# A change to a kernel

A Trainium2 kernel in raw Bass. Each change is traced through the code before it is run; then its result is given, and at the end why.

## The inputs

From the reference program:

~~~python
kernel_name = 'mk_recurrent_d2_jaxref_r8_fd8f37'
~~~

The reference program's inputs, by name, type and shape:

~~~text
L0_attn_x: float32 [4, 512, 512]
L0_attn_wq: float32 [512, 512]
L0_attn_wk: float32 [512, 128]
L0_attn_wv: float32 [512, 128]
L0_attn_wo: float32 [512, 512]
L0_ffn_W_gate: float32 [512, 8]
L0_ffn_b_gate: float32 [8]
L0_ffn_W_e: float32 [8, 512, 512]
L0_ffn_b_e: float32 [8, 512]
L1_attn_Lambda_ri: float32 [64, 2]
L1_attn_p_ri: float32 [64, 2]
L1_attn_q_ri: float32 [64, 2]
L1_attn_Vc_ri: float32 [64, 64, 2]
L1_attn_Ct_ri: float32 [1, 64, 2]
L1_attn_Bp: float32 [64, 1]
L1_attn_D: float32 [1]
L1_attn_log_step: float32 [1]
L1_ffn_weight: float32 [512, 512]
L1_ffn_weight_scale_inv: float32 [4, 4]
L1_ffn_bias: float32 [512]
~~~

## The kernel

This version passes the check below. Parts that the changes do not touch are left out, as marked.

~~~python
from contextlib import ExitStack
import numpy as np
import concourse.bass as bass
from concourse import mybir
from concourse.alu_op_type import AluOpType as ALU
ACT = mybir.ActivationFunctionType
AX = mybir.AxisListType
F32 = mybir.dt.float32
BF16 = mybir.dt.bfloat16
U32 = mybir.dt.uint32
F32R = mybir.dt.float32r
I32 = mybir.dt.int32
P = 128
NB, S, D = 4, 512, 512
KB = D // P
TPB = S // P
NT = NB * TPB
H, HD, KV = 32, 16, 8
R = H // KV
E, TOPK = 8, 2
NS = 64
MT = NT * TOPK + E - 1
MPB = -(-MT // NB)
EPS = 1e-5
NEG = -1.0e30
VW = 32
KVG = 2 * KV * HD + E
NQK = KB + 1
HALF = R // 2
BLOCKS = [(j, t) for j in range(TPB) for t in range(j, TPB)]
PAIRED = [((0, 0), (0, 1)), ((0, 2), (0, 3)), ((2, 2), (2, 3)), ((1, 1), (3, 3)), ((1, 2), (1, 3))]
# ... lines 32 to 41 stand in the diff
    token_tile = 0
    for kind in PLAN:
        units.append((kind, tile if kind == "x" else token_tile))
        tile, token_tile = tile + (kind == "x"), token_tile + (kind == "o")
    assert tile == MT
    work, at = {}, 0
    for b in range(NB):
        for h, counts in enumerate(QUARTERS[b]):
            for gap, n in enumerate(counts):
                work[b, h, gap] = [(*divmod(q, KB),) for q in range(at, at + n)]
                at += n
    assert at == KB * len(units)
    return units, work
UNITS, WORK = schedule()
def times_of(k):
    return {UNITS[n][1]: GAPS * (b * KV + h) + gap for (b, h, gap), quarters in WORK.items() for n, q in quarters
            if q == k and UNITS[n][0] == "x"}
def ended(b, h, *gaps):
    return [UNITS[n] for gap in gaps for n, k in WORK[b, h, gap] if k == KB - 1]
# ... lines 61 to 67 stand in the diff
    return at
TURNS = turns()
def rows_plan():
    gathered, stored, loaded = {}, {}, {}
# ... lines 72 to 77 stand in the diff
        stored.setdefault(divmod(q, 2), []).append(m)
        gathered.setdefault((q // 2, 0) if q > 1 and q % 2 else (max(q // 2 - 1, 0), 2), []).append(m)
    return gathered, stored, loaded
GATHERED, STORED, LOADED = rows_plan()
COLS = {}
_at = 0
for _name, _n in (("ident", P), ("half", 1), ("eps", 1), ("minus", 1), ("mask", S), ("tri", P), ("cos", TPB * 8), ("sin", TPB * 8), ("s4", 16),
                  ("lower", E * E), ("i128", NT), ("i128m", MT + 1), ("tile", MT), ("iota", P), ("tilenum", TOPK * NT), ("part", 1), ("sel", E), ("less", 1)):
    COLS[_name] = (_at, _at + _n)
    _at += _n
NCONST = _at
NFIRST = COLS["minus"][1]
def constants():
    c = np.zeros((P, NCONST), np.float32)
    def put(name, a):
        c[:, COLS[name][0]:COLS[name][1]] = np.asarray(a, np.float32).reshape(-1, COLS[name][1] - COLS[name][0])
    p = np.arange(P)
    put("ident", np.eye(P))
    put("mask", np.where(np.arange(S)[None, :] - (S - P) > p[:, None], NEG, 0.0))
    put("tri", p[:, None] < p[None, :])
    freq = (np.float32(1.0) / np.float32(10000.0) ** (np.arange(0, HD, 2, dtype=np.float32) / np.float32(HD))).astype(np.float32)
    angle = (np.arange(S, dtype=np.float32)[:, None] * freq[None, :]).astype(np.float32).astype(np.float64)
    put("cos", np.cos(angle).reshape(TPB, P, 8).transpose(1, 0, 2).reshape(P, -1))
    put("sin", np.sin(angle).reshape(TPB, P, 8).transpose(1, 0, 2).reshape(P, -1))
    theta = 2 * np.pi * np.arange(D) / D
    s4 = np.stack([1 - np.cos(theta), np.sin(theta), (1 + np.cos(theta)) / 2, -np.sin(theta) / 2])
    put("s4", s4.reshape(4, KB, P).transpose(2, 0, 1).reshape(P, -1))
    put("lower", (np.arange(E)[None, :] < np.arange(E)[:, None]).reshape(1, -1))
    put("i128", P * np.arange(NT)[None, :])
    put("tile", np.arange(MT)[None, :])
    put("i128m", P * np.arange(MT + 1)[None, :])
    put("iota", (p % KB * 32 + p // KB)[None, :])
    put("tilenum", np.arange(TOPK * NT)[None, :] % NT)
    put("part", p)
    put("half", -0.5)
    put("eps", EPS)
    put("minus", -1.0)
    put("less", -1.0 * (p // 8 % 8 == 1))
    put("sel", np.arange(E)[None, :] == p[:, None] % 32)
    ang = 2 * np.pi * ((np.arange(D)[:, None] * np.arange(D)[None, :]) % D) / D
    dft = np.stack([np.cos(ang), -np.sin(ang)]) / D
    return c, dft.astype(np.float32)
def due(n):
    return not isinstance(n, int) or n > 0
def nth(b, u):
    return b * (TPB // 2) + u // 2 + 1
def alone(e):
    e.nop(nofuse=True)
def aligned(address):
    return (address + 31) // 32 * 32
class Steps:
    def __init__(self):
        self.base, self.k, self.loop, self.per, self.start = 0, 0, None, 0, 0
    def one(self):
        self.k += 1
        return 1
    def count(self):
        n = self.base + self.k
        assert n > 0
        return n if self.loop is None else (self.loop - self.start) * self.per + n
    def enter(self, loop, per, start=1):
        self.close()
        self.loop, self.per, self.start = loop, per, start
    def leave(self, start, end):
        assert self.k == self.per, (self.k, self.per)
        self.base += self.per * (end - start)
        self.loop, self.k = None, 0
    def close(self):
        self.base += self.k
        self.k = 0
def build(nc, x_d, wq_d, wk_d, wv_d, wo_d, wg_d, bg_d, we_d, be_d, lam_d, p_d, q_d, vct_d, ct_d, bp_d, dd_d,
          step_d, wft_d, sc_d, bf_d, const_d, dft_d, out_d):
    ctx = ExitStack()
    with ctx:
        def sb(name, shape, dt=F32):
            return ctx.enter_context(nc.sbuf_tensor(name, shape, dt))
        def ps(name, shape, dt=F32):
            return ctx.enter_context(nc.psum_tensor(name, shape, dt))
        def sem(name):
            return ctx.enter_context(nc.semaphore(name))
# ... lines 158 to 191 left out
        slots = sb("slots", [P, TOPK, NT], U32)
# ... lines 193 to 253 left out
        cut = KB * D
# ... lines 255 to 287 left out
        first, second = picks[:, 0], picks[:, 1]
# ... lines 289 to 354 left out
        def dve_a(e, st):
# ... lines 356 to 360 left out
            def ranks(b, piece):
# ... lines 362 to 383 left out
                if piece == 3:
                    e.wait_ge(dve_steps, st.count())
                    f, s = first[:, of_all, :], second[:, of_all, :]
# ... lines 387 to 408 left out
            def rotate(b, u, name, last=None):
# ... lines 410 to 412 left out
                for i, table in enumerate(("cos", "sin")):
                    o4 = rt[:, u % 2, i, off:off + w].rearrange("p (h c d) -> p h c d", h=heads, c=2)
                    tab = const(table)[:, u * 8:u * 8 + 8].unsqueeze(1).unsqueeze(1)
                    if last is not None and i == 1:
                        e.wait_ge(dve_steps, st.count())
                        v.tensor_tensor(o4, x4, tab.to_broadcast([P, heads, 2, 8]), ALU.mult).then_inc(last, 1)
# ... lines 419 to 888 left out
        def dve_slots(e, st):
# ... lines 890 to 911 left out
            v.tensor_copy(slots[:, :, :], slot_f).then_inc(dve_steps, st.one())
            e.wait_ge(dve_steps, st.count())
            v.tensor_scalar(slot_r, slots[:, :, :], P - 1, None, ALU.bitwise_and).then_inc(dve_steps, st.one())
# ... lines 915 to 1062 left out
        def load_stack(e, b, h):
# ... lines 1064 to 1076 left out
            keys, queries, loaded = kt[:, h // 2 % 2, h % 2], qt[:, h // 2 % 2, h % 2], b_ld[h % 4]
            k_rows = qk_d[b][:, D + HD * h:D + HD * (h + 1), :]
            q_rows = qk_d[b][:, R * HD * h:R * HD * (h + 1), :].rearrange("c (s i r) t -> c s i (r t)", s=2, r=HALF)
            for s in range(2):
                for piece, (of_q, of_k) in enumerate(((0, 0), (0, 1), (1, 0))):
                    at = 64 * s + HD * piece
                    if b or h > 1:
                        e.dma_start(keys[at:at + HD].bitcast(F32), k_rows[of_k]).then_inc(loaded, 16)
                    e.dma_start(queries[at:at + HD].bitcast(F32).rearrange("i r t -> i (r t)"), q_rows[of_q, s]).then_inc(loaded, 16)
# ... lines 1086 to 1125 left out
            def next_gather(b, h, slot):
                for m in GATHERED.get((b * NG + h, slot), ()):
                    gather(m)
            values(0)
            for b in range(NB):
                go(b)
            st.close()
        QUERIES_OF = ((3,), (3,), (2, 0), (2, 0), (1, 1))
        LOWEST = -3.0e38
        def first_half(b, h, n):
            return (n + (b * NG + h < 2)) % 2, n // 2
        def turned_at(b, h):
            return bank[(0, 1)[h] if b * NG + h < 2 else 4][:, 0:P]
        def maxima(e, b, h, n):
            v = nc.vector
            s, kind = first_half(b, h, n)
            if n == 0 and due(at := nth_of(1, b, h, 0)):
                e.wait_ge(b_mx, at)
            e.wait_ge(b_s1, nth_of(NJ, b, h, n + 1))
            scores_in = s1_bank(b, h, n)
            at, heads = 0, (0, 1) if kind == 4 else (kind % 2,) * 2
            queries = QUERIES_OF[kind]
            for r, q in zip(heads, queries):
                w = P * (q + 1)
                part = scores_in[:, at:at + w]
                i = v.tensor_tensor_reduce(out=part, in0=part, in1=const("mask")[:, S - w:], scale=1.0, scalar=LOWEST, op0=ALU.add, op1=ALU.max,
                                           accum_out=row_max[:, HALF * s + r, q:q + 1])
                at += w
            i.then_inc(b_m, 1)
        def maxima_columns(e, b, h):
            e.wait_ge(b_m, nth_of(NJ, b, h, NJ))
            rows = row_max.rearrange("p (s r) t -> p s (r t)", s=2)
            nc.vector.tensor_copy(m_cols[:, :, 0:2], rows.unsqueeze(2).to_broadcast([P, 2, 2, HALF * TPB])).then_inc(b_mx, 1)
        def maxima_rows(e, st, b, h):
            v = nc.vector
            e.wait_ge(b_tm, nth_of(1, b, h, 1))
            if due(at := nth_of(32, b, h, 0)):
                e.wait_ge(b_mr, at)
            v.tensor_copy(m_high[:, :], turned_at(b, h)).then_inc(dve_steps, st.one())
            e.wait_ge(dve_steps, st.count())
            v.scalar_tensor_tensor(out=m_rows[:, :], in0=m_high[:, :].bitcast(F32), scalar=const("less"), in1=turned_at(b, h),
                                   op0=ALU.mult, op1=ALU.add).then_inc(b_me, 1)
        def dve_b(e, st):
            v = nc.vector
            def rows_of(b, h):
                e.wait_ge(b_pv, nth_of(4, b, h, 4))
                if due(at := nth_of(1, b, h, 0)):
                    e.wait_ge(b_on, at)
                v.transpose(oe.rearrange("p q c -> p (q c)"), bank[4]).then_inc(b_o, 1)
            def normalise(b, h):
                e.wait_ge(b_o, nth_of(1, b, h, 1))
                v.reciprocal(rsum, oe[:, :, HD]).then_inc(dve_steps, st.one())
                if h % 2 == 0 and due(at := b * PAIRS + h // 2):
                    e.wait_ge(b_o2, at)
                e.wait_ge(dve_steps, st.count())
                v.tensor_tensor(o2[:, :, h % 2 * HD:(h % 2 + 1) * HD], oe[:, :, 0:HD], rsum.unsqueeze(2).to_broadcast([P, QB, HD]), ALU.mult)\
                    .then_inc(b_on, 1)
            def pair_rows(b, i):
                e.wait_ge(b_on, nth_of(1, b, 2 * i, 2))
                if due(at := (b - 1 if i == 0 else b) * TPB):
                    e.wait_ge(b_p, at)
                v.transpose(ot[:, (b * PAIRS + i) % (PAIRS + 1)].rearrange("p t f -> p (t f)"), o2.rearrange("p q c -> p (q c)")).then_inc(b_o2, 1)
            def divided(b, h):
                normalise(b, h)
                if h % 2:
                    pair_rows(b, h // 2)
            def finish(b, h):
                rows_of(b, h)
                divided(b, h)
            def expert_x(m):
                e.wait_ge(m_xl[m % 2], 16 * (m // 2 + 1))
                if m > 1:
                    e.wait_ge(m_y, m - 1)
                v.transpose(xgt[:, m % 2].rearrange("p (c t r) -> p t c r", t=KB, c=KB), xg[m % 2].rearrange("p (t c k) -> p t c k", t=KB, c=KB))\
                    .then_inc(m_xt, 1)
            def go(b):
                for h in range(1 if b == 0 else 0, NG):
                    following = next_group(b, h, 1) if b * NG + h + 1 < NB * NG else None
                    after = next_group(b, h, 2) if b * NG + h + 2 < NB * NG else None
                    if following:
# ... lines 1206 to 1211 stand in the diff
                    if following:
                        for n in (7, 8, 9):
                            maxima(e, *following, n)
                        maxima_columns(e, *following)
                    if later:
                        normalise(*done)
                    if following:
                        maxima_rows(e, st, *following)
                    if later and done[1] % 2:
                        pair_rows(done[0], done[1] // 2)
                    for m in TURNS.get((b, h, 0), ()):
                        expert_x(m)
                    if after:
                        for n in (0, 1, 2):
                            maxima(e, *after, n)
                    if (b, h) == (NB - 1, NG - 1):
                        dve_tap_parts(e)
                        dve_scale(e)
                        dve_taps(e, st)
                        dve_scaled_high(e)
                        dve_scaled_low(e)
                        finish(b, h)
                        prepared(e, st, 0)
                    dve_s4(e, st, b, h)
                    if b == 0 and h in (2, 3):
                        numerators(e, st, h - 2)
                    for m in TURNS.get((b, h, 1), ()):
                        expert_x(m)
            for b in range(NB):
                go(b)
            st.close()
        def projected(e, b, u, from_bank=7):
            e.wait_ge(b_p, b * TPB + (u + 1))
            nc.scalar.copy(s_tok[:, b, u, :], bank[from_bank]).then_inc(b_s, 1)
        def exps(e, b, h, n):
            s, i = n % 2, n // 2
            e.wait_ge(b_s2, nth_of(NJ, b, h, n + 1))
            if due(at := nth_of(4, b, h, VALUES_OF[i] - 4)):
                e.wait_ge(b_pv, at)
            first, second = (BLOCKS.index(block) for block in PAIRED[i])
            nc.scalar.activation(pt[:, s, first:second + 1:second - first].rearrange("p c r q -> p c (r q)"),
                         s2_bank(b, h, n).rearrange("p (c x) -> p c x", c=2), ACT.Exp, scale=HD ** -0.5).then_inc(b_e, 1)
        def act_b(e):
            a = nc.scalar
            def expert_y(m):
                e.wait_ge(m_y, m + 1)
                if m > 1:
                    e.wait_ge(m_st[m % 2], 16 * (m // 2))
                a.activation(yo[:, m % 2, :], bank[7], ACT.Relu).then_inc(m_ye, 1)
            def results(b, h, *gaps):
                for kind, n in ended(b, h, *gaps):
                    if kind == "x":
                        expert_y(n)
                    else:
                        projected(e, n // TPB, n % TPB)
            def go(b):
                for h in range(1 if b == 0 else 0, NG):
                    following = next_group(b, h, 1) if b * NG + h + 1 < NB * NG else None
                    for n in (0, 1, 2, 3):
                        exps(e, b, h, n)
                    results(b, h, 0)
                    for n in (4, 5, 6):
                        exps(e, b, h, n)
                    early = len(WORK[b, h, 1]) > TURN_AFTER
                    if following and early:
                        maximum_rows(e, *following, 1)
                    results(b, h, 1)
                    exps(e, b, h, 7)
                    if following and not early:
                        maximum_rows(e, *following, 1)
                    for n in (8, 9):
                        exps(e, b, h, n)
                    results(b, h, 2, 3)
            for b in range(NB):
                go(b)
                if b == 0:
                    for half in range(2):
                        e.wait_ge(a_ps[half], 16 * NB)
            for u in range(2):
                gate(e, 0, u)
# ... lines 1292 to 1368 left out
        def pe_b(e):
# ... lines 1370 to 1372 left out
            def bank_free(n):
                if n > 0:
                    kind, done = UNITS[n - 1]
                    e.wait_ge(m_ye if kind == "x" else b_s, done + 1)
# ... lines 1377 to 1393 left out
                    e.wait_ge(b_wo, 16 * 2 * R)
                e.wait_ge(b_o2, b * PAIRS + k + 1)
                i = t.matmul(bank[to], ot[:, (b * PAIRS + k) % (PAIRS + 1), u, :], wo[:, k, :], start=(k == 0), stop=(k == KB - 1))
                if k == KB - 1:
                    i.then_inc(b_p, 1)
            def quarters(b, h, gap, first=0, end=None):
                for n, k in WORK[b, h, gap][first:end]:
                    kind, at = UNITS[n]
                    if k == 0:
                        bank_free(n)
                    if kind == "x":
                        expert(at, k)
                    else:
                        project(at // TPB, at % TPB, k)
            ex = {}
            def go(b):
                for h in range(1 if b == 0 else 0, NG if b < NB - 1 else NG - 1):
                    following = next_group(b, h, 1)
                    after = next_group(b, h, 2) if b * NG + h + 2 < NB * NG else None
                    scores(e, (3, 4, 5, 6), following, (0, 1, 2, 3), (b, h))
                    quarters(b, h, 0)
                    scores(e, (7, 8, 9), following, (4, 5, 6), (b, h))
                    quarters(b, h, 1, 0, TURN_AFTER)
                    turn_maxima(e, *following)
                    quarters(b, h, 1, TURN_AFTER)
                    scores(e, (0, 1, 2), after, (7, 8, 9), (b, h))
                    quarters(b, h, 2)
                    for j in ORDER:
                        values(e, b, h, j)
                    quarters(b, h, 3)
            def last_group(b, h):
                taken = (0, 0), (0, 1), (0, 2), (1, 0), (1, 1), (1, 2), (2, 0), (2, 1), (2, 2), (3, 0), (3, 1), (3, 2)
                def fill(first, end):
                    for u, k in taken[first:end]:
                        if (u, k) == (0, 0):
                            e.wait_ge(m_ye, MT)
                        if (u, k) == (1, 0):
                            e.wait_ge(b_me, NB * NG)
                        if (u, k) == (2, 0):
                            e.wait_ge(b_e, NB * NG * NJ)
                        project(b, u, k, PROJECT_BANK[u])
                e.wait_ge(b_m, NB * NG * NJ)
                fill(0, 2)
                scores(e, (), None, (0, 1, 2), (b, h))
                fill(2, 3)
                scores(e, (), None, (3, 4), (b, h))
                pe_taps(e, 0)
                scores(e, (), None, (5, 6, 7), (b, h))
                values(e, b, h, ORDER[0])
                fill(3, 4)
                scores(e, (), None, (8, 9), (b, h))
                pe_taps(e, 1)
                fill(4, 5)
                values(e, b, h, ORDER[1])
                fill(5, 6)
                values(e, b, h, ORDER[2])
                fill(6, 7)
                values(e, b, h, ORDER[3])
                fill(7, 12)
            for b in range(NB):
                go(b)
            last_group(NB - 1, NG - 1)
            return project
        def sp_b(e):
            def shuffles(b, h, place):
                for m in LOADED.get((b * NG + h, place), ()):
                    e.wait_ge(m_xs[m % 3], 16 * (m // 3 + 1))
                    if m > 1:
                        e.wait_ge(m_xt, m - 1)
                    if m == 1:
                        e.wait_ge(m_be, 9)
                    e.dma_start(xg[m % 2], x_rows[m]).then_inc(m_xl[m % 2], 16)
                for m in STORED.get((b * NG + h, place), ()):
                    e.wait_ge(m_x[m % 3], 16 * (m // 3 + 1))
                    e.dma_start(x_quarters[m], xr[m % 3].rearrange("p (c f) -> p c f", c=KB)).then_inc(m_xs[m % 3], 16)
            def stores(b, h, *gaps):
                for kind, m in ended(b, h, *gaps):
                    if kind == "x":
                        e.wait_ge(m_ye, m + 1)
                        e.dma_start(y_t[m], yo[:, m % 2, :]).then_inc(m_st[m % 2], 16)
# ... lines 1474 to 1479 stand in the diff
                    shuffles(b, h, 1)
                    if b * NG + h + 4 < NB * NG:
                        load_stack(e, *next_group(b, h, 4))
                    stores(b, h, 2, 3)
                    transform(b, h)
                    if (b, h) in STORES:
                        store_parts(e, NB - 1, STORES.index((b, h)))
                    if (b, h) in WEIGHTS:
                        out_weights(WEIGHTS.index((b, h)))
            STORES, WEIGHTS = [(0, 2), (0, 4)], [(0, 1), (0, 3), (0, 5), (0, 6)]
            TABLE = {1: (0,), 2: (1,), 3: (2,), 4: (3, 4), 5: (5, 6), 6: (7,)}
            def transform(b, h):
                for n in TABLE.get(h, ()) if b == NB - 1 else ():
                    if n == 0:
                        e.wait_ge(b_v, NB)
                        for half in range(2):
                            e.wait_ge(a_ps[half], 16 * NB)
                    c, k = divmod(n, KB)
                    if n == KB + 1:
                        for m in range(MT - 3, MT):
                            e.wait_ge(m_xs[m % 3], 16 * (m // 3 + 1))
                    e.dma_start(dft[c][:, k, :], dft_d[c, k * P:(k + 1) * P]).then_inc(c_dft, 16)
            def out_weights(r):
                for g in range(2):
                    at = VW * r + HD * g
                    e.dma_start(wo[at:at + HD], wo_d.rearrange("(k g r d) n -> g r d k n", g=2, r=R, d=HD)[g, r]).then_inc(b_wo, 16)
            for s in range(2):
                maximum_rows(e, 0, 0, s)
            for par in range(2):
                e.wait_ge(a_kvg[par], NT // 2)
            for x in (E - 2, E - 1):
                load_expert(e, x)
            for h in (2, 3):
                load_stack(e, 0, h)
            for b in range(NB):
                go(b)
        w_lin, c_x, c_g_o = w_e[:, 0], w_e[:, 1], w_e[:, 7]
        c_y = w_e[:, 2:4].rearrange("p e (t k) d -> p (e t) k d", k=TOPK)
        dft = [v_tok.rearrange("p b u n -> p (b u n)").rearrange("p (k n) -> p k n", k=KB), s_tok[:, NB - 1]]
        c_xn = w_e[:, 6, 0:2]
        c_g, c_o = c_g_o[:, 0:2], c_g_o[:, 2:4]
        c_xh = parts("c_xh", [P, 2, KB, P], "arena", 0)
        c_xl = parts("c_xl", [P, 2, KB, P], "arena", 2 * D)
        w_high = parts("w_high", [P, KB, D], "arena", OT_END)
        w_low = parts("w_low", [P, KB, D], "w_e", 0)
        toep_high = parts("toep_high", [P, D], "arena", OT_END + KB * D)
        toep_low = parts("toep_low", [P, D], "toep", 0)
        c_st = take([P, TPB, 8])
        c_mv = take([P, TPB, 2])
        c_rstd = take([P, TPB, 1])
        c_shift = take([P, TPB, 1])
        c_scale = take([P, KB, KB])
        c_bias = be_f
        taps = take([P, P + D], restart=2 * 2 * D)
        c_dft = sem("c_dft")
        c_w, c_ws, c_ts = sem("c_w"), sem("c_ws"), sem("c_ts")
        c_lo = sems("c_lo", 2)
        c_ld, c_ga = sems("c_ld", TPB), sems("c_ga", TPB)
        c_gate, c_x1, c_stat, c_root, c_r, c_n = (sems(n, 2) for n in ("c_gate", "c_x1", "c_stat", "c_root", "c_r", "c_n"))
        c_tr, c_te, c_lin, c_conv, c_pre, c_sil, c_prod, c_done = (
            sems(n, 2) for n in ("c_tr", "c_te", "c_lin", "c_conv", "c_pre", "c_sil", "c_prod", "c_done"))
        c_out = sems("c_out", TPB)
        def gate(e, b, u):
            e.wait_ge(c_ga[u], b * 32 + 32)
            nc.scalar.activation(c_y[:, u, 1, :], c_y[:, u, 0, :], ACT.Silu, scale=1.0 / TOPK).then_inc(c_gate[u % 2], 1)
        def sp_c(e):
            e.wait_ge(m_y, MT)
            e.dma_start(w_lin, wft_d.rearrange("(k p) n -> p k n", p=P)).then_inc(c_w, 16)
            e.dma_start(c_bias, bf_d.partition_broadcast(P)).then_inc(c_w, 16)
            e.dma_start(c_scale, sc_d.partition_broadcast(P)).then_inc(c_w, 16)
            for u in range(TPB):
                e.dma_start(c_x[:, u, :], x_t[u]).then_inc(c_ld[u], 16)
            sp_taps(e)
            def store(b, u):
                e.wait_ge(c_done[u % 2], nth(b, u))
                e.dma_start(out_t[b * TPB + u], c_o[:, u % 2, :]).then_inc(c_out[u], 16)
            def go(b, more):
                for u in range(TPB):
                    if more:
                        e.wait_ge(c_x1[u % 2], nth(b, u))
# ... lines 1560 to 1572 left out
        def rows(e, b, u):
# ... lines 1574 to 1583 left out
            e.indirect_dma_start(c_y[:, u, 0, :], None, y_d, bass.IndirectOffsetOnAxis(ap=slots[:, 0, n:n + 1], axis=0))\
             .then_inc(c_ga[u], 16)
        def more_rows(e, b, u):
# ... lines 1587 to 1589 left out
            e.indirect_dma_start(c_y[:, u, 0, :], None, y_d, bass.IndirectOffsetOnAxis(ap=slots[:, 1, n:n + 1], axis=0),
# ... lines 1591 to 1862 left out
~~~

## The check

Each version is built for the chip and then run in the instruction-level simulator with its race detector on. The run must end, and the outputs must be finite and agree with the reference within bounds. A version can fail by a data race, a semaphore race, a deadlock, NaN or inf, wrong values, a read of memory that it has not written, or a refusal by the build. The simulator fills memory that was never written with NaN and refuses most reads of bytes that still belong to an earlier tile. The race detector takes semaphore waits and drains, with what follows from them, as order. Queue order serves between TensorE's matmuls and transposes, except in the row-tile case below; on another engine it does not order a compute instruction's write after an earlier compute instruction's read, whatever the distance. It also counts as data races, when nothing orders them, two engines on one PSUM bank and 32-partition quadrant, reads included; two matmuls from different row tiles of one tiling mode into one bank and quadrant; and two Pool instructions in which different Q7 cores both read or both write the same 16 partitions, the cores being counted from each operand's start partition. A wait on an engine's compute instruction covers its earlier compute instructions. Most reads of SBUF or PSUM bytes last written under another tensor's name are refused, padding included.

## Change 1, to the kernel above

~~~diff
--- before.py
+++ after.py
@@ -32,10 +32,11 @@
 ORDER = [0, 2, 3, 1]
 GAPS = 4
 TURN_AFTER = 3
-PLAN = "x" * 12 + ("ooxoo" + "x" * 9) * 2 + "ooxoo" + "x" * 6
+PLAN = "x" * 13 + ("ooxoo" + "x" * 9) * 2 + "ooxoo" + "x" * 5
 BACK, EIGHT, FRONT, SIX = (2, 2, 2, 0), (2, 4, 2, 0), (2, 3, 1, 0), (2, 2, 2, 0)
 NONE = (0,) * GAPS
-SIZES = [NONE, (0, 0, 2, 2)] + [BACK, EIGHT, EIGHT, FRONT] * 6 + [SIX, SIX] + [BACK, EIGHT, FRONT, NONE]
+FIVE, SEVEN = (2, 2, 1, 0), (2, 3, 2, 0)
+SIZES = [NONE, (0, 3, 4, 0)] + [BACK, EIGHT, EIGHT, FRONT] * 6 + [FIVE, FIVE] + [BACK, SEVEN, FRONT, NONE]
 QUARTERS = [SIZES[KV * b:KV * (b + 1)] for b in range(NB)]
 def schedule():
     units, tile = [], 0
@@ -61,7 +62,7 @@
 def turns():
     first, last, at = times_of(0), times_of(KB - 1), {}
     for m in range(MT):
-        free = last[m - 2] if m > 1 else GAPS
+        free = last[m - 2] if m > 1 else 2
         slots = [t for t in range(free, first[m]) if t % GAPS in (1, 2)]
         t = max([t for t in slots if t < first[m] - 1] or slots)
         at.setdefault((t // (GAPS * KV), t // GAPS % KV, t % GAPS - 1), []).append(m)
@@ -72,6 +73,11 @@
     places = {m: (b * KV + h, slot) for (b, h, slot), tiles in TURNS.items() for m in tiles}
     for m in range(MT):
         g, slot = places[m - 2] if m > 1 else (0, 1)
+        if m < 2:
+            gathered.setdefault((0, 0), []).append(m)
+            stored.setdefault((0, 0), []).append(m)
+            loaded.setdefault((0, 2), []).append(m)
+            continue
         q = 2 * g + 1 if slot == 0 else 2 * (g + 1)
         loaded.setdefault(divmod(q, 2), []).append(m)
         q -= 2 if m > 3 else 1
@@ -1206,6 +1212,8 @@
                         for n in (3, 4, 5, 6):
                             maxima(e, *following, n)
                     done, later = next_group(b, h, -1), h > 0 and following
+                    if done == (0, 0):
+                        expert_x(0)
                     rows_of(*done)
                     if not later:
                         divided(*done)
@@ -1474,6 +1482,7 @@
             def go(b):
                 for h in range(NG):
                     shuffles(b, h, 0)
+                    shuffles(b, h, 2)
                     if b * NG + h + 1 < NB * NG:
                         maximum_rows(e, *next_group(b, h, 1), 0)
                     stores(b, h, 0, 1)
~~~

### Trace

1. The diff, hunk by hunk.
 - Hunk 1: `PLAN` moves one "x" from the tail to the head. `SIZES` changes for group 1, groups 26 and 27, and group 29. This touches `UNITS`, `WORK`, `TURNS` and bank 7 use.
 - Hunk 2: in `turns()`, the earliest time for tiles 0 and 1 goes from 4 to 2.
 - Hunk 3: `rows_plan()` puts gather and store of tiles 0 and 1 at (0, 0) and their load at (0, 2). This touches `xr`, `xg`, `m_x`, `m_xs`, `m_xl`.
 - Hunk 4: DVE calls `expert_x(0)` when `done == (0, 0)`. This touches `xg[0]`, `xgt` slot 0 and `m_xt`.
 - Hunk 5: SP also runs `shuffles(b, h, 2)`.

2. Totals. MT = 16*2 + 7 = 39. The new PLAN has 13 + 10 + 10 + 1 + 5 = 39 "x" and 12 "o", so 51 units and 204 quarters. SIZES gives 0 + 7 + 28*6 + 5 + 5 + 6 + 7 + 6 + 0 = 204 over 2 + 24 + 2 + 4 = 32 groups. Both `assert tile == MT` and `assert at == KB * len(units)` hold.

3. Projections, question: does an "o" unit now run before its rows exist? Batch 0's first "o" is unit 13, quarter 52. Cumulative counts are 7 after group 1, 35 after group 5, 49 after group 7. Group 8 takes 49, 50 in gap 0, 51 to 54 in gap 1 and 55, 56 in gap 2. Project k = 3 (quarter 55) waits `b_o2` >= 4, and DVE reaches `pair_rows(0, 3)` through `divided(*done)` in group 8 before `maxima` 7. Middle block: unit 27, quarter 108, in group 16 gap 1, the same shape. Last block: quarter 164, in group 24 gap 1 (163 to 166), ending at 183 in group 27 gap 1, before `pair_rows(3, 1)` of group 28 wants `b_p` >= 12. These close.

4. Times of the first tiles. Group 1 is (0, 3, 4, 0): time 5 holds quarters 0, 1, 2 and time 6 holds 3, 4, 5, 6. Group 2 is (2, 2, 2, 0): time 8 holds 7, 8; time 9 holds 9, 10; time 10 holds 11, 12. So first/last are: tile 0: 5/6; tile 1: 6/8; tile 2: 8/10; tile 3: 10/13.

5. Turns by hand.
 - m = 0: range(2, 5), slots [2], t = 2, key (0, 0, 1).
 - m = 1: range(2, 6), slots [2, 5]. The filter `t < first[m] - 1` is t < 5, which keeps only 2. Key (0, 0, 1) again.
 - m = 2: free = 6, range(6, 8), slots [6], key (0, 1, 1).
 - m = 3: free = 8, range(8, 10), slots [9], the filter t < 9 is empty, so 9, key (0, 2, 0).
 Thus `TURNS[(0, 0, 1)] = [0, 1]`.

6. Who consumes key (0, 0, 1)? `expert_x` is local to `dve_b`, which stands complete. Its loop is `for h in range(1 if b == 0 else 0, NG)`, so `TURNS.get((b, h, 1))` is never asked for (0, 0). Question: does anything call `expert_x(1)`? No line in `dve_b` does. Tile 1 is never transposed into `xgt[:, 1]`.

7. The loads. In `rows_plan`, m = 2 and 3 take places (0, 1), so q = 2 and both load at (1, 0), store at (0, 1) and gather at (0, 2). On SP in group 0, place 0 stores tiles 0 and 1 after `m_x[m % 3]` >= 16, then place 2 loads them after `m_xs` >= 16, tile 1 also after `m_be` >= 9. Whether Pool calls `next_gather(0, 0, 0)` and what raises `m_be` is in omitted lines, so nothing is decided on those.

8. Forward run of group 1. DVE does `expert_x(0)`: `m_xl[0]` >= 16, `m_xt` becomes 1. It stands before maxima 7 to 9, so PE's quarters 0 to 2 in gap 1 do not block `turn_maxima`. PE's quarter 3 in gap 2 finishes tile 0, and `m_y` becomes 1. ACT does exps 8 and 9, whose scores precede gap 2, then `expert_y(0)` in `results(b, h, 2, 3)`, so `bank_free(1)` gets `m_ye` >= 1. PE is then at quarter 4, expert(1, 0).

9. Does a wait keep expert(1) off slot 1? The body of `expert` is omitted; its natural gate is `m_xt` >= m + 1, here 2. DVE runs `expert_x(2)` at the end of group 1: `m_xl[0]` >= 32, from SP's tile 2 load gated on `m_xt` >= 1, and `m_y` >= 1, which is met. Its increment makes `m_xt` 2, but it wrote `xgt[:, 0]`, since `m % 2` is 0. So the gate opens on the wrong tile's transpose. `xgt[:, 1]` first gets data from `expert_x(3)`, which waits `m_y` >= 2, that is after expert(1) itself. PE therefore reads tile 1's operand from bytes that no instruction has written as `xgt`.

10. Correction to the scope of step 9: other faults follow from the same missing call. SP's load of tile 3 into `xg[1]` waits `m_xs[0]` >= 32 and `m_xt` >= 2. The missing `expert_x(1)` would have waited `m_xl[1]` >= 16, so no wait on `m_xl[1]` stands between the tile 1 DMA and the tile 3 DMA. The Trainium skill's DMA page says two DMAs through one queue are not ordered in completion. Both write `xg[1]`, which is a possible race. It would arise at the same `m_xt` = 2 moment.

11. Further on, with the same gate, `m_xt` lags by one. In group 2 gap 0, quarter 8 is expert(2, 0), wanting `m_xt` >= 3, which only `expert_x(3)` at (0, 2, 0) gives. DVE reaches it only after `maxima` 7 to 9 of the following group, whose scores PE issues after gap 0. That is a cycle, so a deadlock, but it comes after expert(1) in group 1.

12. The remaining piece: `shuffles(b, h, 2)` matters only at (0, 2), since other loads and stores use `divmod(q, 2)` with places 0 and 1. It closes for every group above 0.

13. Weighing. The root fault is certain from printed lines: tile 1 has no `expert_x`. The first consequence met by PE is the read of unwritten `xgt` slot 1 in group 1, ahead of the group 2 cycle; the `xg[1]` write pair is the near rival. The omitted gate in `expert` leaves some doubt between a refused read and a hang. The forecast is a refused read of memory never written.

Verdict before the run: it reads memory that it has not written, or goes out of bounds (chance of passing: 4 in 100).

### Result

The version deadlocked.

~~~text
DeadlockException: Deadlock detected!
simulate(): machine quiescent with 17 timeline(s) still parked — deadlock:
  core 0 I-12202: parked on SemWait { wait: SyncWait { sync_type: semaphore, id: 193, ant_name: Some("m_xt"), wait_mode: sem_ge_imm, wait_value: Some(3), wait_reg: None }, receive_overhead_ns: 12 }
  core 0 I-1733: parked on SemWait { wait: SyncWait { sync_type: semaphore, id: 181, ant_name: Some("b_s1"), wait_mode: sem_ge_imm, wait_value: Some(38), wait_reg: None }, receive_overhead_ns: 7 }
  core 0 I-288: parked on SemWait { wait: SyncWait { sync_type: semaphore, id: 193, ant_name: Some("m_xt"), wait_mode: sem_ge_imm, wait_value: Some(3), wait_reg: None }, receive_overhead_ns: 0 }
[cut]
~~~

## Trying a fix

Steps 6 and 11 found it: without `expert_x(1)`, PE's `expert(2, 0)` likely holds one `m_xt` 3 wait, SP's tile 4 load the other, DVE's maxima 7 `b_s1` 38. The new `else 2` is at fault for tile 1. The shift also likely traps ACT's `early` order.

~~~diff
--- before.py
+++ after.py
@@ -63,5 +63,5 @@
     first, last, at = times_of(0), times_of(KB - 1), {}
     for m in range(MT):
-        free = last[m - 2] if m > 1 else 2
+        free = last[m - 2] if m > 1 else (2, GAPS)[m]
         slots = [t for t in range(free, first[m]) if t % GAPS in (1, 2)]
         t = max([t for t in slots if t < first[m] - 1] or slots)
@@ -1281,5 +1281,5 @@
                     for n in (4, 5, 6):
                         exps(e, b, h, n)
-                    early = len(WORK[b, h, 1]) > TURN_AFTER
+                    early = len(WORK[b, h, 1]) > TURN_AFTER and all(k < KB - 1 for _, k in WORK[b, h, 1][:TURN_AFTER])
                     if following and early:
                         maximum_rows(e, *following, 1)
~~~

Tile 1 turns at (0, 1, 0), before quarter 4; tile 2 then makes `m_xt` 3. Tile 3 stores at (1, 0) and loads at (1, 1). In group 3, quarter 15 ends tile 3 and quarter 16 waits `m_ye` before `turn_maxima`, while ACT's early `maximum_rows` likely needs that turn; the second edit puts the result first. Left-out waits, or reuse of memory under the earlier first transpose and loads, remain the risk. Chance of passing: 72 in 100.

The patched version passed the check.

The run confirms the whole patch in the simulator; it was not run on a chip. Moving tile 1's turn cures the fault. The `early` edit rests on a guess at the left-out `maximum_rows`, and no run tested it alone. With these `SIZES` it makes `early` false in every group, so ACT's turn before `exps(e, b, h, 7)` is given up. Key (0, 0, 1) still holds tile 0, served by the literal `expert_x(0)`. Shifting `SIZES` is another place for the order.

## Why change 1 failed

The rule is in the code: a wait is met only by increments that get issued, and a turn filed under a key that no loop reads issues none unless another call makes it, as the literal `expert_x(0)` does for tile 0. Before the change the earliest time was `GAPS`, which kept both first tiles in group 1, where `dve_b` starts. A chip would hang too, since the engines synchronise only through semaphores (Trainium skill, architecture page).

The trace in hindsight. Steps 5, 6 and 11 reached the cause and the cycle. Step 13 went wrong in ranking "the read of unwritten `xgt` slot 1" first. It assumed that PE's read of tile 1's operand would be refused, though the allocation of `xgt` and the body of `expert` are not printed. Step 9's claim about never-written bytes has the same weakness: the missing `expert_x(1)` proves that the transpose is absent, not what those bytes hold. The run went past tile 1 and reported no refusal. The cycle of step 11 followed from printed lines, apart from the natural gate on `m_xt`, and should have led.

Step 10's possible race, on the `xg[1]` loads, was not reported. In the patched version `expert_x(1)` waits `m_xl[1]` >= 16 before its increment, and SP's load of tile 3 waits `m_xt` >= 2, which now includes that increment.

The recount of steps 2 to 4 agrees. The trace did not ask where units end within gap 1, which decides whether ACT's early `maximum_rows` can stand before a result that PE awaits. No run showed that likely cycle.

To carry over. When a schedule table gives work a key, check that some loop looks up each key or that another call does its work, and count the semaphore's increments against its next waits. If one increment is missing, rank a cycle that needs only one unprinted wait, as here the gate in `expert`, above a refused read that depends on an unprinted allocation.
